# Cross-attention followed by shared and top-two routed expert feed-forward layers

A Trainium2 kernel in raw Bass, and a series of changes to it. Each change is traced through the code, then its result is given.

The kernel runs three phases, each with its own SBUF tensors, an eight-bank PSUM tensor and semaphores. The attention phase works through 8 batches of 4 token tiles. The shared phase pipelines 32 tiles of 128 tokens through normalisation, a shared gated layer and routing, scatters token and weight pairs, and splits expert weights into high and low halves. The experts phase makes 72 visits: GpSimd gathers rows, the tensor engine transposes and multiplies with three products per split pair, the scalar and vector engines apply the gated activation, and GpSimd scatter-adds the weighted rows. Each engine runs its own instruction stream; counting semaphores and two-slot buffers order them.

## The inputs

The reference program's inputs, by name, type and shape:

~~~text
x: float32 [8, 512, 512]
ctx_1024: float32 [8, 512, 512]
mask_1x1xSxS2_ik0: int32 [1, 1, 512, 512]
L0_xattn_wq: float32 [512, 512]
L0_xattn_wk: float32 [512, 64]
L0_xattn_wv: float32 [512, 64]
L0_xattn_wo: float32 [512, 512]
L0_ffn_Wr: float32 [512, 8]
L0_ffn_Wg: float32 [8, 512, 256]
L0_ffn_Wu: float32 [8, 512, 256]
L0_ffn_Wd: float32 [8, 256, 512]
L0_ffn_Sg: float32 [512, 512]
L0_ffn_Su: float32 [512, 512]
L0_ffn_Sd: float32 [512, 512]
L0_ffn_expert_bias: float32 [8]
~~~

## The kernel

This version passes the check below. Parts that the changes do not touch are left out, as marked.

~~~python
import math
from contextlib import ExitStack
import numpy as np
import concourse.bass as bass
from concourse import mybir
F32, F32R, I32, U32 = mybir.dt.float32, mybir.dt.float32r, mybir.dt.int32, mybir.dt.uint32
ALU = mybir.AluOpType
ACT = mybir.ActivationFunctionType
P = 128
B, L, D = 8, 512, 512
TOKENS = B * L
TILES = TOKENS // P
TT = L // P
DC = D // P
H, KVH, DK = 16, 2, 32
REP = H // KVH
KV = KVH * DK
GH = P // DK
HG = H // GH
RING = GH + 2
E, F, FS = 8, 256, 512
FC = F // P
CW = 2 * F + D // FC
VISITS = TOKENS * 2 // P + E
SLOTS = E * TOKENS + (VISITS + 1) * P
NO_TOKEN = 1 << 20
EPS = 1e-5
MASKED = 2.0 ** 100
HUGE = 3.0e38
def alone(eng, passed):
    eng.sem_inc(passed, 1)
def tables(nc):
# ... lines 33 to 41 left out
    def constant(name, array):
        return nc.inline_tensor(array.astype(np.float32), name=name).ap()
    return dict(
# ... lines 45 to 48 left out
        columns=constant("c_columns", np.concatenate([np.arange(P)[:, None], np.tile(np.arange(E), (P, 1))], 1)),
# ... lines 50 to 52 left out
def attention_phase(nc, k, x_rows, ctx_rows, mask, wq, wk, wv, wo, x2_rows):
    with ExitStack() as ctx:
        def sb(name, shape, dt=F32):
            return ctx.enter_context(nc.sbuf_tensor("a_" + name, shape, dt))
# ... lines 57 to 91 left out
        psum = ctx.enter_context(nc.psum_tensor("a_psum", [P, 8, 512], F32))
# ... lines 93 to 99 left out
        s = {n: ctx.enter_context(nc.semaphore("a_" + n)) for n in names.split()}
        x_loaded, ctx_loaded, res_loaded, stored = (
            [ctx.enter_context(nc.semaphore(f"a_{n}{i}")) for i in range(2)] for n in ("x_in", "ctx_in", "x_res", "stored"))
        STATS, XN, XT, Q, KT, WO = ({slot: t for t, slot in enumerate(slots)} for slots in (
            (3, 4, 7, 8), (4, 5, 8, 9), (5, 6, 9, 10), (6, 7, 10, 11), (8, 9, 12, 13), (2, 3, 4, 5)))
        OUT_BANK = 5
        def t_bank(h, c):
            return 2 + (TT * h + c + (h == H - 1)) % 3
        def evacuated_by_act(h, c):
            return c % 2 == 0
        def evacuated(n, act):
            return sum(evacuated_by_act(i // TT, i % TT) == act for i in range(n))
        ET, VT = evacuated(H * TT, True), evacuated(H * TT, False)
# ... lines 113 to 156 left out
        KINDS = {"xT": (TT, 1, "xT_split"), "ctxT": (TT, 1, "ctxT_ready"), "q": (TT, 1, "q_rotated"), "kv": (TT, 1, "kv_read"),
# ... lines 158 to 173 left out
        with nc.Block() as block:
            @block.sync
            def _(sp):
                for i in range(2):
                    sp.sem_inc(stored[i], 16)
                def load_tile(b, t):
                    wait_count(sp, s["xn_ready"], b * TT + (TT + t - 1))
                    sp.dma_start(x_in[:, t % 2], x_rows[b * TT + (TT + t)]).then_inc(x_loaded[t % 2], 16)
                    wait_count(sp, s["ctx_used"], b * TT + (TT + t - 1))
                    sp.dma_start(ctx_in[:, t % 2], ctx_rows[b * TT + (TT + t)]).then_inc(ctx_loaded[t % 2], 16)
                def load_residual(b, t):
                    sp.dma_start(x_res[:, t % 2], x_rows[b * TT + (t - TT)]).then_inc(res_loaded[t % 2], 16)
                def store(b, t):
                    sp.wait_ge(s["x2_ready"], b * TT + (t - TT + 1))
                    sp.dma_start(x2_rows[b * TT + (t - TT)], x2[:, t % 2]).then_inc(stored[t % 2], 16)
                def body(part, b, par):
                    if part == "start":
                        for dst, src in ((ident, k["ident"]), (pick_raw, k["pick"]), (rope_q, k["rope_q"]), (rope_k, k["rope_k"])):
                            sp.dma_start(dst[:], src).then_inc(s["const_in"], 16)
                        load_tile(b, 0)
                        sp.dma_start(probs[:, 0], wq.rearrange("(c p) n -> p c n", p=P)).then_inc(s["wq_in"], 16)
                        sp.dma_start(wkv[:, :, 0:KV], wk.rearrange("(c p) n -> p c n", p=P)).then_inc(s["kv_in"], 16)
                        sp.dma_start(wkv[:, :, KV:2 * KV], wv.rearrange("(c p) n -> p c n", p=P)).then_inc(s["kv_in"], 16)
                        load_tile(b, 1)
                        sp.dma_start(probsT[:, 0].bitcast(I32), mask.rearrange("a b (t p) k -> p (a b t) k", p=P)).then_inc(s["mask_in"], 16)
                        sp.dma_start(probs[:, 1], wo.rearrange("(c p) n -> p c n", p=P)).then_inc(s["wo_in"], 16)
                        load_tile(b, 2)
                        load_tile(b, 3)
                        return
                    if part != "first":
                        load_residual(b, 0)
                        load_residual(b, 1)
                    if part in ("first", "middle"):
                        load_tile(b, 0)
                        load_tile(b, 1)
                    if part != "first":
                        for t in range(TT):
                            store(b, t)
                            if t + 2 < TT:
                                load_residual(b, t + 2)
                    if part in ("first", "middle"):
                        load_tile(b, 2)
                        load_tile(b, 3)
                bodies(sp, body)
                for i in range(2):
                    sp.wait_ge(stored[i], 16 + 16 * B * TT // 2)
            @block.gpsimd
            def _(pool):
                def inverse_root(b, t):
                    pool.wait_ge(s["moments_ready"], upto(b, "xT", t))
                    nc.gpsimd.tensor_tensor(rstd[:], moments[:, 1:2], half[:], ALU.pow).then_inc(s["rstd_ready"], 1)
# ... lines 225 to 363 left out
            def _(pe):
# ... lines 365 to 395 left out
                def project_q(part, b, t, c):
                    if c == 0:
                        pe.wait_ge(s["xT_rounded"], upto(b, "xT", t))
                        pe.wait_ge(s["xT_split"], upto(b, "xT", t))
                        turn(part, b, "q", t)
                    last = product(bank(part, "q", t), xT_hi[:, t % 2, P * c:P * (c + 1)], xT_lo[:, t % 2, P * c:P * (c + 1)], wq_hi, wq_lo, c)
# ... lines 402 to 413 left out
                def scores(part, b, par, h, t):
# ... lines 415 to 419 left out
                    wait_count(pe, s["low_ready"], b * (H * TT) + (TT * h + t - 1))
                    nc.tensor.matmul(psum[:, t % 2], qT[:, h % 2, P * t:P * (t + 1)], kT[:, batch, at // REP], start=True, stop=True).then_inc(s["s_filled"], 1)
                def turn_probs(part, b, h, c):
                    if c == 0:
# ... lines 424 to 427 left out
                    if i >= 0 or part != "first":
                        back, i = (0, i) if i >= 0 else (1, i + H * TT)
                        if evacuated_by_act(i // TT, i % TT):
                            pe.wait_ge(s["t_freed_act"], b * ET + (evacuated(i + 1, True) - back * ET))
                        else:
                            pe.wait_ge(s["t_freed_vec"], b * VT + (evacuated(i + 1, False) - back * VT))
                    four(psum[:, t_bank(h, c)], lambda t: probs[:, h % 2, t, P * c:P * (c + 1)], ident).then_inc(s["t_filled"], 1)
                def weighted(b, par, g, c):
                    if c == 0:
                        pe.wait_ge(s["t_freed_act"], b * ET + evacuated(TT * GH * (g + 1), True))
                        pe.wait_ge(s["t_freed_vec"], b * VT + evacuated(TT * GH * (g + 1), False))
                        wait_count(pe, s["att_ready"], upto(b, "spread", g - 1))
# ... lines 440 to 452 left out
                def spread_inverse(part, b, g):
                    pe.wait_ge(s["inverseT_ready"], upto(b, "inverse", g))
                    nc.tensor.matmul(turn(part, b, "spread", g), pick[:], inverseT[:], start=True, stop=True).then_inc(s["spread_filled"], 1)
                def project_out(part, b, t, c):
                    if c == 0:
# ... lines 458 to 532 left out
            def _(dve):
                def moments_of(b, t):
                    n = upto(b, "xT", t)
                    dve.wait_ge(x_loaded[t % 2], b * 32 + (48 + 16 * (t // 2)))
                    nc.vector.bn_stats(stats[:], x_in[:, t % 2]).then_inc(s["stats_ready"], 1)
                    dve.wait_ge(s["stats_ready"], n)
                    alone(dve, s["passed"])
# ... lines 540 to 544 left out
                def normalise(b, t):
                    n = upto(b, "xT", t)
                    dve.wait_ge(s["rstd_ready"], n)
                    wait_count(dve, s["xT_rounded"], n - 1)
                    nc.vector.tensor_scalar(xn[:], x_in[:, t % 2], moments[:, 0:1], rstd[:, 0:1], ALU.subtract, ALU.mult).then_inc(s["xn_ready"], 1)
                def x_low(part, b, t):
                    dve.wait_ge(s["xT_rounded"], upto(b, "xT", t))
                    nc.vector.tensor_tensor(xT_lo[:, t % 2], bank(part, "xT", t), xT_hi[:, t % 2].bitcast(F32), ALU.subtract).then_inc(s["xT_split"], 1)
                def rotate(src, table, t, heads, cos_part, sin_part):
                    halves = src.rearrange("p (h r d) -> p h r d", h=heads, r=2)
# ... lines 555 to 587 left out
                def invert(b, g):
# ... lines 589 to 593 left out
                    dve.wait_ge(s["inverse_rounded"], n)
                    nc.vector.tensor_tensor(inverse_hl[:, :, 1], inverse[:], inverse_hl[:, :, 0].bitcast(F32), ALU.subtract).then_inc(s["inverse_ready"], 1)
                def scale(b, g):
                    n = upto(b, "spread", g)
# ... lines 598 to 606 left out
                def body(part, b, par):
                    if part == "start":
# ... lines 609 to 613 left out
                        dve.wait_ge(s["wq_rounded"], 1)
                        nc.vector.tensor_tensor(wq_lo[:], probs[:, 0], wq_hi[:].bitcast(F32), ALU.subtract).then_inc(s["weights_split"], 1)
                        x_low(part, b, 0)
                        moments_of(b, 1)
                        normalise(b, 1)
                        for t in range(TT):
                            projected_kv(part, b, par, t)
                            if t == 0:
                                dve.wait_ge(s["wo_rounded"], 1)
                                nc.vector.tensor_tensor(wo_lo[:], probs[:, 1], wo_hi[:].bitcast(F32), ALU.subtract).then_inc(s["weights_split"], 1)
                                dve.wait_ge(s["mask_in"], 16)
                                nc.vector.tensor_scalar(bias[:], probsT[:, 0].bitcast(I32), 0.0, MASKED, ALU.is_equal, ALU.mult).then_inc(s["bias_ready"], 1)
                            projected_q(part, b, t)
                            if t + 1 < TT:
# ... lines 628 to 672 left out
def shared_phase(nc, k, x2_rows, xn_rows, out_rows, wr, sg, su, sd, expert_bias, wg, wu, wd, pairs, halves, tile_table):
    with ExitStack() as ctx:
        def sb(name, shape, dt=F32):
            return ctx.enter_context(nc.sbuf_tensor("b_" + name, shape, dt))
        def sem(name):
            return ctx.enter_context(nc.semaphore("b_" + name))
# ... lines 679 to 704 left out
        psum = ctx.enter_context(nc.psum_tensor("b_psum", [P, 8, 512], F32))
        XT, GATE, UP, DOWN, HT, LOGITS, RANK = 0, 1, 2, 3, 5, 6, 7
# ... lines 707 to 712 left out
        x_loaded, res_loaded, xn_stored, acc_stored, w_loaded, scattered = (
            [sem(f"{n}{i}") for i in range(2)] for n in ("x_in", "x_res", "xn_stored", "acc_stored", "w_in", "scattered"))
        def pipeline(eng, step):
            step(0, 0, True, False)
            with eng.Fori(0, (TILES - 2) // 2) as i:
                step(2 * i + 1, 1, False, False)
                step(2 * i + 2, 0, False, False)
            step(TILES - 1, 1, False, True)
        with nc.Block() as block:
            @block.sync
            def _(sp):
                for i in range(2):
                    sp.sem_inc(xn_stored[i], 16)
                    sp.sem_inc(acc_stored[i], 16)
                def load_x(n, q):
                    sp.wait_ge(s["x_used"], n + 1)
                    sp.dma_start(x_in[:, q], x2_rows[n % TILES]).then_inc(x_loaded[q], 16)
                load_x(0, 0)
                sp.dma_start(ident[:], k["ident"]).then_inc(s["ident_in"], 16)
                sp.dma_start(raw[:, 0], sg.rearrange("(c p) n -> p c n", p=P)).then_inc(s["raw_in0"], 16)
                for dst, src in ((tri, k["tri"]), (ones, k["ones"]), (columns, k["columns"])):
                    sp.dma_start(dst[:], src).then_inc(s["const_in"], 16)
                sp.dma_start(router[:], wr.rearrange("(c p) n -> p c n", p=P)).then_inc(s["wr_in"], 16)
                sp.dma_start(router_bias[:], expert_bias.rearrange("(a e) -> a e", a=1).broadcast_to([P, E])).then_inc(s["bias_in"], 16)
                sp.dma_start(raw[:, 1], su.rearrange("(c p) n -> p c n", p=P)).then_inc(s["raw_in1"], 16)
                load_x(1, 1)
                sp.dma_start(raw[:, 2], sd.rearrange("(c p) n -> p c n", p=P)).then_inc(s["raw_in2"], 16)
                sp.wait_ge(s["clear_ready"], 2)
                sp.dma_start(pairs.rearrange("(p s) w -> p s w", p=P), unused[:]).then_inc(s["slots_clear"], 16)
                wd_quarters = wd.rearrange("e f d -> e (f d)").rearrange("e (p c d) -> e c p d", p=P, c=DC)
                def load_w(n, q):
                    sp.wait_ge(s["w_used"], n + 1)
                    sp.dma_start(w_raw[:, q, 0:F], wg.rearrange("e (c p) f -> (e c) p f", p=P)[n]).then_inc(w_loaded[q], 16)
                    sp.dma_start(w_raw[:, q, F:2 * F], wu.rearrange("e (c p) f -> (e c) p f", p=P)[n]).then_inc(w_loaded[q], 16)
                    sp.dma_start(w_raw[:, q, 2 * F:CW], wd_quarters[n // DC, n % DC]).then_inc(w_loaded[q], 16)
                def step(n, q, first, last):
                    if first:
                        load_w(0, 0)
                    else:
                        sp.wait_ge(s["w_stored"], n * 32)
                        alone(sp, s["passed"])
                    if not last:
                        load_x(n + 2, q)
                        load_w(n + 1, 1 - q)
                    sp.wait_ge(s["res_used"], n + 1)
                    sp.dma_start(x_res[:, q], x2_rows[n]).then_inc(res_loaded[q], 16)
                    sp.wait_ge(s["xn_ready"], n + 1)
                    sp.dma_start(xn_rows[n], xn[:, q]).then_inc(xn_stored[q], 16)
                    sp.wait_ge(s["w_ready"], n + 1)
                    sp.dma_start(halves[n, 0], w_hi[:, q].bitcast(F32)).then_inc(s["w_stored"], 16)
                    sp.dma_start(halves[n, 1], w_lo[:, q].bitcast(F32)).then_inc(s["w_stored"], 16)
                    if not first:
                        sp.wait_ge(s["acc_ready"], n)
                        sp.dma_start(out_rows[n - 1], acc[:, 1 - q]).then_inc(acc_stored[1 - q], 16)
                pipeline(sp, step)
                sp.wait_ge(s["acc_ready"], TILES)
                sp.dma_start(out_rows[TILES - 1], acc[:, 1]).then_inc(acc_stored[1], 16)
                sp.wait_ge(s["table_ready"], 1)
                sp.dma_start(tile_table.rearrange("(p w) -> p w", w=2), table[:]).then_inc(s["table_out"], 16)
                sp.wait_ge(s["table_out"], 16)
                sp.wait_ge(x_loaded[0], 8 * TILES + 16)
                sp.wait_ge(s["w_stored"], 32 * TILES)
                for i in range(2):
                    sp.wait_ge(xn_stored[i], 8 * TILES + 16)
                    sp.wait_ge(acc_stored[i], 8 * TILES + 16)
            @block.gpsimd
            def _(pool):
                pool.sem_inc(s["w_used"], 2)
                pool.sem_inc(s["pair_used"], 2)
                nc.gpsimd.memset(half[:], -0.5).then_inc(s["half_ready"], 1)
                nc.gpsimd.memset(unused[:, :, 0], NO_TOKEN).then_inc(s["clear_ready"], 1)
                nc.gpsimd.memset(unused[:, :, 1], 0).then_inc(s["clear_ready"], 1)
                pool.wait_ge(s["half_ready"], 1)
                def inverse_root(n, q):
                    pool.wait_ge(s["moments_ready"], n + 1)
                    nc.gpsimd.tensor_tensor(rstd[:, q:q + 1], moments[:, 1:2], half[:], ALU.pow).then_inc(s["rstd_ready"], 1)
                def scatter(n, q, first=False):
                    pool.wait_ge(s["pair_ready"], n + 1)
                    alone(pool, s["passed"])
                    for j in range(2):
                        pool.indirect_dma_start(out=pairs, out_offset=bass.IndirectOffsetOnAxis(ap=slot[:, q, j:j + 1], axis=0),
                                                in_=pair[:, q, j], in_offset=None).then_inc(scattered[q], 16)
                    if not first:
                        pool.wait_ge(scattered[1 - q], (n - 1 - (1 - q)) * 16 + 32)
                        pool.sem_inc(s["pair_used"], 1)
                def step(n, q, first=False, last=False):
                    if first:
                        inverse_root(0, 0)
                    if not last:
                        inverse_root(n + 1, 1 - q)
                    pool.wait_ge(w_loaded[q], (n - q) * 24 + 48)
                    alone(pool, s["passed"])
                    nc.gpsimd.tensor_copy(w_hi[:, q], w_raw[:, q]).then_inc(s["pool_step"], 1)
                    pool.wait_ge(s["pool_step"], n + 1)
                    nc.gpsimd.tensor_tensor(w_lo[:, q], w_raw[:, q], w_hi[:, q].bitcast(F32), ALU.subtract).then_inc(s["w_ready"], 1)
                    pool.wait_ge(s["w_ready"], n + 1)
                    pool.sem_inc(s["w_used"], 1)
                step(0, 0, first=True)
                pool.wait_ge(s["slots_clear"], 16)
                step(1, 1)
                scatter(0, 0, first=True)
                with pool.Fori(0, (TILES - 2) // 2) as i:
                    step(2 * i + 2, 0)
                    scatter(2 * i + 1, 1)
                    step(2 * i + 3, 1)
                    scatter(2 * i + 2, 0)
                scatter(TILES - 1, 1)
                for i in range(2):
                    pool.wait_ge(scattered[i], 16 * TILES)
            @block.scalar
            def _(act):
                def x_high(n):
                    act.wait_ge(s["xT_filled"], n + 1)
                    nc.scalar.activation(xT[:], psum[:, XT], ACT.Copy).then_inc(s["xT_copied"], 1)
                    act.wait_ge(s["xT_copied"], n + 1)
                    nc.scalar.activation(xT_hi[:], xT[:], ACT.Copy).then_inc(s["xT_rounded"], 1)
                def round_weights(hi, at):
                    act.wait_ge(s[f"raw_in{at}"], 16)
                    nc.scalar.activation(hi[:], raw[:, at], ACT.Copy).then_inc(s["rounded"], 1)
                def hidden_high(n):
                    act.wait_ge(s["hT_filled"], n + 1)
                    nc.scalar.activation(hT_hi[:], psum[:, HT], ACT.Copy).then_inc(s["hT_rounded"], 1)
                def route(n):
                    act.wait_ge(s["gap_ready"], n + 1)
                    nc.scalar.activation(e_gap[:], gap[:], ACT.Exp).then_inc(s["e_gap_ready"], 1)
                def step(n, q, first, last):
                    if first:
                        round_weights(sg_hi, 0)
                        x_high(0)
                        round_weights(su_hi, 1)
                        round_weights(sd_hi, 2)
                    else:
                        hidden_high(n - 1)
                    act.wait_ge(s["gate_filled"], n + 1)
                    nc.scalar.activation(act_half[:], psum[:, GATE], ACT.Tanh, scale=0.5).then_inc(s["squashed"], 1)
                    if not last:
                        x_high(n + 1)
                    route(n)
                pipeline(act, step)
                hidden_high(TILES - 1)
            @block.tensor
            def _(pe):
                pe.wait_ge(s["ident_in"], 16)
                def x_transposes(n, q):
                    pe.wait_ge(s["xn_ready"], n + 1)
                    if not isinstance(n, int) or n > 0:
                        pe.wait_ge(s["xT_copied"], n)
                    for c in range(DC):
                        last = nc.tensor.transpose(psum[:, XT, P * c:P * (c + 1)], xn[:, q, P * c:P * (c + 1)], ident[:])
                    last.then_inc(s["xT_filled"], 1)
# ... lines 863 to 869 left out
                def down(n, q):
                    pe.wait_ge(s["hT_rounded"], n + 1)
                    pe.wait_ge(s["hT_split"], n + 1)
                    pe.wait_ge(s["res_used"], n + 1)
                    product(psum[:, DOWN + q], hT_hi, hT_lo, sd_hi, sd_lo).then_inc(s["down_filled"], 1)
                def rank(n):
                    pe.wait_ge(s["picked_ready"], n + 1)
                    nc.tensor.matmul(psum[:, RANK, 0:E], tri[:], picked[:], start=True, stop=False)
                    nc.tensor.matmul(psum[:, RANK, 0:E], ones[:], counted[:], start=False, stop=True).then_inc(s["rank_filled"], 1)
                def step(n, q, first, last):
                    if first:
                        x_transposes(0, 0)
                        pe.wait_ge(s["split"], 1)
                    else:
                        rank(n - 1)
                    pe.wait_ge(s["xT_rounded"], n + 1)
                    pe.wait_ge(s["xT_split"], n + 1)
                    product(psum[:, GATE], xT_hi, xT_lo, sg_hi, sg_lo).then_inc(s["gate_filled"], 1)
                    if first:
                        pe.wait_ge(s["consts_ready"], 1)
                        pe.wait_ge(s["split"], 3)
                        pe.wait_ge(s["wr_in"], 16)
                    product(psum[:, UP], xT_hi, xT_lo, su_hi, su_lo).then_inc(s["up_filled"], 1)
                    pe.wait_ge(s["xT_copied"], n + 1)
                    for c in range(DC):
                        mm = nc.tensor.matmul(psum[:, LOGITS, 0:E], xT[:, P * c:P * (c + 1)], router[:, c], start=(c == 0), stop=(c == DC - 1))
                    mm.then_inc(s["logits_filled"], 1)
                    if not last:
                        x_transposes(n + 1, 1 - q)
                    if not first:
                        down(n - 1, 1 - q)
                    pe.wait_ge(s["hidden_ready"], n + 1)
                    for c in range(DC):
                        mm = nc.tensor.transpose(psum[:, HT, P * c:P * (c + 1)], hidden[:, P * c:P * (c + 1)], ident[:])
                    mm.then_inc(s["hT_filled"], 1)
                pipeline(pe, step)
                rank(TILES - 1)
                down(TILES - 1, 1)
                pe.wait_ge(s["pair_ready"], TILES)
                nc.tensor.matmul(psum[:, RANK, 0:E], ones[:], counted[:], start=True, stop=True).then_inc(s["counts_filled"], 1)
            @block.vector
            def _(dve):
# ... lines 912 to 919 left out
                def moments_of(n, q):
                    dve.wait_ge(x_loaded[q], per_slot(n, q))
                    then(nc.vector.bn_stats(stats[:], x_in[:, q]))
                    alone(dve, s["passed"])
                    then(nc.vector.bn_aggr(moments[:], stats[:]))
                    nc.vector.tensor_scalar(moments[:, 1:2], moments[:, 1:2], EPS, None, ALU.add).then_inc(s["moments_ready"], 1)
                def normalise(n, q):
                    dve.wait_ge(s["rstd_ready"], n + 1)
                    dve.wait_ge(xn_stored[q], per_slot(n, q))
                    nc.vector.tensor_scalar(xn[:, q], x_in[:, q], moments[:, 0:1], rstd[:, q:q + 1], ALU.subtract, ALU.mult).then_inc(s["xn_ready"], 1)
                    dve.wait_ge(s["xn_ready"], n + 1)
                    dve.sem_inc(s["x_used"], 1)
                def split_weights(lo, hi, at):
                    dve.wait_ge(s["rounded"], at + 1)
                    nc.vector.tensor_tensor(lo[:], raw[:, at], hi[:].bitcast(F32), ALU.subtract).then_inc(s["split"], 1)
                def per_slot(n, q):
                    return (n - q) * 8 + 16
                def x_low(n):
                    dve.wait_ge(s["xT_rounded"], n + 1)
                    nc.vector.tensor_tensor(xT_lo[:], xT[:], xT_hi[:].bitcast(F32), ALU.subtract).then_inc(s["xT_split"], 1)
                def hidden_low(n):
                    dve.wait_ge(s["hT_rounded"], n + 1)
                    nc.vector.tensor_tensor(hT_lo[:], psum[:, HT], hT_hi[:].bitcast(F32), ALU.subtract).then_inc(s["hT_split"], 1)
                def add(n, q):
                    dve.wait_ge(s["down_filled"], n + 1)
                    dve.wait_ge(res_loaded[q], per_slot(n, q))
                    dve.wait_ge(acc_stored[q], per_slot(n, q))
                    nc.vector.tensor_tensor(acc[:, q], psum[:, DOWN + q], x_res[:, q], ALU.add).then_inc(s["acc_ready"], 1)
                    dve.wait_ge(s["acc_ready"], n + 1)
                    dve.sem_inc(s["res_used"], 1)
                def choose(n):
# ... lines 951 to 953 left out
                    then(nc.vector.max(best[:], logits[:]))
                    nc.vector.tensor_tensor(gap[:], best[:, 1:2], best[:, 0:1], ALU.subtract).then_inc(s["gap_ready"], 1)
                    then(nc.vector.max_index(best_at[:], best[:], logits[:]))
                    then(nc.vector.tensor_copy(best_f[:], best_at[:, 0:2]))
# ... lines 958 to 960 left out
                def assign(n, q):
# ... lines 962 to 968 left out
                    then(nc.vector.scalar_tensor_tensor(slot_f[:], best_f[:], float(TOKENS), place[:], ALU.mult, ALU.add))
                    dve.wait_ge(s["pair_used"], n + 1)
                    nc.vector.tensor_copy(slot[:, q], slot_f[:])
                    nc.vector.tensor_copy(pair[:, q, :, 0], token[:].broadcast_to([P, 2]))
# ... lines 973 to 976 left out
                def step(n, q, first, last):
                    if first:
                        moments_of(0, 0)
                        normalise(0, 0)
                        split_weights(sg_lo, sg_hi, 0)
                        x_low(0)
                        moments_of(1, 1)
                        split_weights(su_lo, su_hi, 1)
                        normalise(1, 1)
                        split_weights(sd_lo, sd_hi, 2)
                        dve.wait_ge(s["const_in"], 48)
                        dve.wait_ge(s["bias_in"], 16)
                        nc.vector.memset(counted[:], 0.0)
                        then(nc.vector.tensor_copy(token[:], columns[:, 0:1]))
                        nc.vector.memset(best_f[:], 0.0).then_inc(s["consts_ready"], 1)
                    else:
                        hidden_low(n - 1)
                        if not last:
                            normalise(n + 1, 1 - q)
                    dve.wait_ge(s["squashed"], n + 1)
                    then(nc.vector.scalar_tensor_tensor(act_half[:], act_half[:], 1.0, psum[:, GATE], ALU.add, ALU.mult))
                    if not first:
                        assign(n - 1, 1 - q)
                    dve.wait_ge(s["up_filled"], n + 1)
                    nc.vector.scalar_tensor_tensor(hidden[:], act_half[:], 0.5, psum[:, UP], ALU.mult, ALU.mult).then_inc(s["hidden_ready"], 1)
                    if not last:
                        x_low(n + 1)
                    choose(n)
                    if not first:
                        add(n - 1, 1 - q)
                    if not last:
                        moments_of(n + 2, q)
# ... lines 1009 to 1036 left out
                then(nc.vector.scalar_tensor_tensor(table_f[:, 1:2], table_f[:, 0:1], float(TOKENS), table_f[:, 2:3], ALU.mult, ALU.add))
                nc.vector.tensor_copy(table[:], table_f[:, 0:2]).then_inc(s["table_ready"], 1)
def experts_phase(nc, k, xn_rows, out, halves, pairs, tile_table):
    with ExitStack() as ctx:
        def sb(name, shape, dt=F32):
            return ctx.enter_context(nc.sbuf_tensor("e_" + name, shape, dt))
        def sem(name):
            return ctx.enter_context(nc.semaphore("e_" + name))
        CHUNKS = E * DC
        w_hi, w_lo = sb("w_hi", [P, CHUNKS, CW], F32R), sb("w_lo", [P, CHUNKS, CW], F32R)
        ident = sb("ident", [P, P])
        table = sb("table", [1, 2 * P], I32)
        pairs_sb = sb("pairs", [P, VISITS + 1, 2], I32)
        take, current = sb("take", [P, 2], I32), sb("current", [P, 2, 2], I32)
        x = sb("x", [P, 2, D])
        xT_hi, xT_lo = sb("xT_hi", [P, D], F32R), sb("xT_lo", [P, D], F32R)
        hidden = sb("hidden", [P, F])
        hT_hi, hT_lo = sb("hT_hi", [P, F], F32R), sb("hT_lo", [P, F], F32R)
        y = sb("y", [P, D])
        psum = ctx.enter_context(nc.psum_tensor("e_psum", [P, 8, 512], F32))
        XT, GATE_UP, HT, DOWN = 0, 1, 3, 4
        names = "const_in table_in w_in cleared pair_in take_ready current_ready x_used xT_filled xT_rounded xT_split gate_filled squashed vec_step "
        names += "hidden_ready hT_filled hT_rounded hT_split down_filled y_ready y_used added passed"
        s = {n: sem(n) for n in names.split()}
        x_in = [sem(f"x_in{i}") for i in range(2)]
        def pipeline(eng, step):
            step(0, 0, True, False)
            with eng.Fori(0, (VISITS - 2) // 2) as i:
                step(2 * i + 1, 1, False, False)
                step(2 * i + 2, 0, False, False)
            step(VISITS - 1, 1, False, True)
        def per_slot(n, q):
            return (n - q) * 8 + 16
        with nc.Block() as block:
            @block.sync
            def _(sp):
                sp.dma_start(ident[:], k["ident"]).then_inc(s["const_in"], 16)
                sp.dma_start(table[:], tile_table.rearrange("(a n) -> a n", a=1)).then_inc(s["table_in"], 16)
                sp.wait_ge(s["table_in"], 16)
                for e in range(E):
                    for i, w in enumerate((w_hi, w_lo)):
                        sp.dma_start(w[:, DC * e:DC * (e + 1)].bitcast(F32), halves[DC * e:DC * (e + 1), i].rearrange("c p n -> p c n")).then_inc(s["w_in"], 16)
                    with sp.Fori(VISITS // E * e, VISITS // E * (e + 1) + (e == E - 1)) as n:
                        row = sp.value_load(table[0:1, bass.ds(2 * n + 1, 1)], min_val=0, max_val=SLOTS - P)
                        sp.dma_start(pairs_sb[:, bass.ds(n, 1)], pairs[bass.ds(row, P)].unsqueeze(1)).then_inc(s["pair_in"], 16)
                        sp.wait_ge(s["pair_in"], 16 * n + 16)
                        alone(sp, s["passed"])
                    sp.wait_ge(s["w_in"], 32 * (e + 1))
            @block.gpsimd
            def _(pool):
                pool.wait_ge(s["cleared"], 1)
                def fetch(n, q):
                    pool.wait_ge(s["pair_in"], 16 * n + 16)
                    alone(pool, s["passed"])
                    pool.wait_ge(s["x_used"], n + 1)
                    alone(pool, s["passed"])
                    nc.gpsimd.tensor_copy(take[:, q:q + 1], pairs_sb[:, bass.ds(n, 1), 0]).then_inc(s["take_ready"], 1)
                    pool.wait_ge(s["take_ready"], n + 1)
                    alone(pool, s["passed"])
                    pool.indirect_dma_start(out=x[:, q], out_offset=None, in_=xn_rows, in_offset=bass.IndirectOffsetOnAxis(ap=take[:, q:q + 1], axis=0),
                                            bounds_check=TOKENS - 1, oob_is_err=False).then_inc(x_in[q], 16)
                def give(n, q):
                    pool.wait_ge(s["y_ready"], n + 2)
                    alone(pool, s["passed"])
                    pool.indirect_dma_start(out=out, out_offset=bass.IndirectOffsetOnAxis(ap=current[:, q, 0:1], axis=0), in_=y[:], in_offset=None,
                                            bounds_check=TOKENS - 1, oob_is_err=False, compute_op=ALU.add).then_inc(s["added"], 16)
                    pool.wait_ge(s["added"], 16 * n + 16)
                    pool.sem_inc(s["y_used"], 1)
                    alone(pool, s["passed"])
                def step(n, q, first, last):
                    if first:
                        fetch(0, 0)
                        fetch(1, 1)
                    if not last:
                        fetch(n + 2, q)
                    nc.gpsimd.tensor_copy(current[:, q], pairs_sb[:, bass.ds(n, 1)].rearrange("p a w -> p (a w)")).then_inc(s["current_ready"], 1)
                    if not first:
                        give(n - 1, 1 - q)
                pool.sem_inc(s["y_used"], 1)
                pipeline(pool, step)
                give(VISITS - 1, 1)
                pool.wait_ge(x_in[0], per_slot(VISITS, 0))
            @block.scalar
            def _(act):
                act.sem_inc(s["y_ready"], 1)
                def x_high(n):
                    act.wait_ge(s["xT_filled"], n + 1)
                    nc.scalar.activation(xT_hi[:], psum[:, XT], ACT.Copy).then_inc(s["xT_rounded"], 1)
                def weigh(n, q):
                    act.wait_ge(s["down_filled"], n + 1)
                    act.wait_ge(s["current_ready"], n + 1)
                    act.wait_ge(s["y_used"], n + 1)
                    nc.scalar.activation(y[:], psum[:, DOWN], ACT.Copy, scale=current[:, q, 1:2].bitcast(F32)).then_inc(s["y_ready"], 1)
                def step(n, q, first, last):
                    if first:
                        x_high(0)
                    act.wait_ge(s["gate_filled"], n + 1)
                    nc.scalar.activation(hidden[:], psum[:, GATE_UP, 0:F], ACT.Tanh, scale=0.5).then_inc(s["squashed"], 1)
                    if not first:
                        weigh(n - 1, 1 - q)
                    if not last:
                        x_high(n + 1)
                    act.wait_ge(s["hT_filled"], n + 1)
                    nc.scalar.activation(hT_hi[:], psum[:, HT, 0:F], ACT.Copy).then_inc(s["hT_rounded"], 1)
                pipeline(act, step)
                weigh(VISITS - 1, 1)
            @block.tensor
            def _(pe):
                pe.wait_ge(s["const_in"], 16)
                pe.wait_ge(s["table_in"], 16)
                def x_transposes(n, q):
                    pe.wait_ge(x_in[q], per_slot(n, q))
                    for c in range(DC):
                        last = nc.tensor.transpose(psum[:, XT, P * c:P * (c + 1)], x[:, q, P * c:P * (c + 1)], ident[:])
                    last.then_inc(s["xT_filled"], 1)
                def expert_of(n):
                    return pe.value_load(table[0:1, bass.ds(2 * n, 1)], min_val=0, max_val=E - 1)
                def three(out, lh, ll, rh, rl, start, stop):
                    nc.tensor.matmul(out, lh, rh, start=start, stop=False)
                    nc.tensor.matmul(out, lh, rl, start=False, stop=False)
                    return nc.tensor.matmul(out, ll, rh, start=False, stop=stop)
                def down(n, e):
                    pe.wait_ge(s["hT_rounded"], n + 1)
                    pe.wait_ge(s["hT_split"], n + 1)
                    pe.wait_ge(s["y_ready"], n + 1)
                    for j in range(FC):
                        at = bass.ds(DC * e + FC * j, FC)
                        last = three(psum[:, DOWN], hT_hi[:, P * j:P * (j + 1)], hT_lo[:, P * j:P * (j + 1)],
                                     w_hi[:, at, 2 * F:CW], w_lo[:, at, 2 * F:CW], j == 0, j == FC - 1)
                    last.then_inc(s["down_filled"], 1)
                def step(n, q, first, last):
                    if first:
                        x_transposes(0, 0)
                    e = expert_of(n)
                    pe.wait_ge(s["w_in"], 32 * e + 32)
                    pe.wait_ge(s["xT_rounded"], n + 1)
                    pe.wait_ge(s["xT_split"], n + 1)
                    for c in range(DC):
                        at = bass.ds(DC * e + c, 1)
                        mm = three(psum[:, GATE_UP], xT_hi[:, P * c:P * (c + 1)], xT_lo[:, P * c:P * (c + 1)],
                                   w_hi[:, at, 0:2 * F], w_lo[:, at, 0:2 * F], c == 0, c == DC - 1)
                    mm.then_inc(s["gate_filled"], 1)
                    if not first:
                        down(n - 1, expert_of(n - 1))
                    if not last:
                        x_transposes(n + 1, 1 - q)
                    pe.wait_ge(s["hidden_ready"], n + 1)
                    for j in range(FC):
                        mm = nc.tensor.transpose(psum[:, HT, P * j:P * (j + 1)], hidden[:, j:F:FC], ident[:])
                    mm.then_inc(s["hT_filled"], 1)
                pipeline(pe, step)
                down(VISITS - 1, expert_of(VISITS - 1))
            @block.vector
            def _(dve):
                nc.vector.memset(x[:], 0.0).then_inc(s["cleared"], 1)
                dve.sem_inc(s["x_used"], 2)
                def x_low(n):
                    dve.wait_ge(s["xT_rounded"], n + 1)
                    dve.sem_inc(s["x_used"], 1)
                    nc.vector.tensor_tensor(xT_lo[:], psum[:, XT], xT_hi[:].bitcast(F32), ALU.subtract).then_inc(s["xT_split"], 1)
                def step(n, q, first, last):
                    if first:
                        x_low(0)
                    dve.wait_ge(s["squashed"], n + 1)
                    nc.vector.scalar_tensor_tensor(hidden[:], hidden[:], 1.0, psum[:, GATE_UP, 0:F], ALU.add, ALU.mult).then_inc(s["vec_step"], 1)
                    dve.wait_ge(s["vec_step"], n + 1)
                    nc.vector.scalar_tensor_tensor(hidden[:], hidden[:], 0.5, psum[:, GATE_UP, F:2 * F], ALU.mult, ALU.mult).then_inc(s["hidden_ready"], 1)
                    if not last:
                        x_low(n + 1)
                    dve.wait_ge(s["hT_rounded"], n + 1)
                    nc.vector.tensor_tensor(hT_lo[:], psum[:, HT, 0:F], hT_hi[:].bitcast(F32), ALU.subtract).then_inc(s["hT_split"], 1)
                pipeline(dve, step)
ROUTE_STEPS = 28
def build(nc, x, ctx, mask, wq, wk, wv, wo, wr, wg, wu, wd, sg, su, sd, expert_bias, out):
    def scratch(name, shape, dt=F32):
        return nc.dram_tensor(name, shape, dt, kind="Internal").ap()
    def tiles(rows):
        return rows.rearrange("(t p) d -> t p d", p=P)
    x2, xn = scratch("x2_rows", (TOKENS, D)), scratch("xn_rows", (TOKENS, D))
# ... lines 1216 to 1222 left out
_INS = ["x", "ctx_1024", "mask_1x1xSxS2_ik0"] + [f"L0_xattn_{n}" for n in ("wq", "wk", "wv", "wo")]
_INS += [f"L0_ffn_{n}" for n in ("Wr", "Wg", "Wu", "Wd", "Sg", "Su", "Sd", "expert_bias")]
def kernel(**inputs):
# ... lines 1226 to 1231 left out
    for name in _INS:
        a = _np.ascontiguousarray(inputs[name])
        arrays[f"in_{name}"] = a
        args.append(nc.dram_tensor(f"in_{name}", a.shape, _mybir.dt.from_np(a.dtype), kind="ExternalInput").ap())
    out = nc.dram_tensor("out_0", (B, L, D), _mybir.dt.float32, kind="ExternalOutput").ap()
# ... lines 1237 to 1239 left out
~~~

## The check

Each version is built for the chip and then run in the instruction-level simulator with its race detector on. The run must end, and the outputs must be finite and agree with the reference within bounds. A version can fail by a data race (a PSUM bank conflict among them), a semaphore race, a deadlock, NaN or inf, wrong values, a read of memory that it has not written, or a refusal by the build. The simulator fills memory that was never written with NaN and refuses most reads of bytes that still belong to an earlier tile.

## Change 1, to the kernel above

~~~diff
--- before.py
+++ after.py
@@ -1043,10 +1043,11 @@
         def sem(name):
             return ctx.enter_context(nc.semaphore("e_" + name))
         CHUNKS = E * DC
+        PER_EXPERT = 2 * DC * 16
         w_hi, w_lo = sb("w_hi", [P, CHUNKS, CW], F32R), sb("w_lo", [P, CHUNKS, CW], F32R)
         ident = sb("ident", [P, P])
         table = sb("table", [1, 2 * P], I32)
-        pairs_sb = sb("pairs", [P, VISITS + 1, 2], I32)
+        pairs_sb = sb("pairs", [P, VISITS, 2], I32)
         take, current = sb("take", [P, 2], I32), sb("current", [P, 2, 2], I32)
         x = sb("x", [P, 2, D])
         xT_hi, xT_lo = sb("xT_hi", [P, D], F32R), sb("xT_lo", [P, D], F32R)
@@ -1072,16 +1073,29 @@
             def _(sp):
                 sp.dma_start(ident[:], k["ident"]).then_inc(s["const_in"], 16)
                 sp.dma_start(table[:], tile_table.rearrange("(a n) -> a n", a=1)).then_inc(s["table_in"], 16)
-                sp.wait_ge(s["table_in"], 16)
-                for e in range(E):
+                def load_weights(e, c):
                     for i, w in enumerate((w_hi, w_lo)):
-                        sp.dma_start(w[:, DC * e:DC * (e + 1)].bitcast(F32), halves[DC * e:DC * (e + 1), i].rearrange("c p n -> p c n")).then_inc(s["w_in"], 16)
-                    with sp.Fori(VISITS // E * e, VISITS // E * (e + 1) + (e == E - 1)) as n:
+                        sp.dma_start(w[:, DC * e + c].bitcast(F32), halves[DC * e + c, i]).then_inc(s["w_in"], 16)
+                def load_pairs(start, end):
+                    with sp.Fori(start, end) as n:
                         row = sp.value_load(table[0:1, bass.ds(2 * n + 1, 1)], min_val=0, max_val=SLOTS - P)
                         sp.dma_start(pairs_sb[:, bass.ds(n, 1)], pairs[bass.ds(row, P)].unsqueeze(1)).then_inc(s["pair_in"], 16)
                         sp.wait_ge(s["pair_in"], 16 * n + 16)
                         alone(sp, s["passed"])
-                    sp.wait_ge(s["w_in"], 32 * (e + 1))
+                load_weights(0, 0)
+                load_weights(0, 1)
+                sp.wait_ge(s["table_in"], 16)
+                load_pairs(0, 2)
+                load_weights(0, 2)
+                load_weights(0, 3)
+                load_pairs(2, VISITS // E)
+                sp.wait_ge(s["w_in"], PER_EXPERT)
+                for e in range(1, E):
+                    tiles = VISITS // E * e
+                    for c in range(DC):
+                        load_weights(e, c)
+                        load_pairs(tiles + 2 * c, tiles + (2 * c + 2 if c + 1 < DC else VISITS // E))
+                        sp.wait_ge(s["w_in"], PER_EXPERT * e + 32 * (c + 1))
             @block.gpsimd
             def _(pool):
                 pool.wait_ge(s["cleared"], 1)
@@ -1100,22 +1114,33 @@
                     alone(pool, s["passed"])
                     pool.indirect_dma_start(out=out, out_offset=bass.IndirectOffsetOnAxis(ap=current[:, q, 0:1], axis=0), in_=y[:], in_offset=None,
                                             bounds_check=TOKENS - 1, oob_is_err=False, compute_op=ALU.add).then_inc(s["added"], 16)
+                def given(n):
                     pool.wait_ge(s["added"], 16 * n + 16)
                     pool.sem_inc(s["y_used"], 1)
                     alone(pool, s["passed"])
-                def step(n, q, first, last):
-                    if first:
-                        fetch(0, 0)
-                        fetch(1, 1)
-                    if not last:
-                        fetch(n + 2, q)
+                def current_pairs(n, q):
                     nc.gpsimd.tensor_copy(current[:, q], pairs_sb[:, bass.ds(n, 1)].rearrange("p a w -> p (a w)")).then_inc(s["current_ready"], 1)
-                    if not first:
-                        give(n - 1, 1 - q)
+                def step(n, q, fetches=True, goes_on=True):
+                    give(n, q)
+                    if fetches:
+                        fetch(n + 4, q)
+                    given(n)
+                    if goes_on:
+                        current_pairs(n + 2, q)
                 pool.sem_inc(s["y_used"], 1)
-                pipeline(pool, step)
-                give(VISITS - 1, 1)
-                pool.wait_ge(x_in[0], per_slot(VISITS, 0))
+                fetch(0, 0)
+                fetch(1, 1)
+                current_pairs(0, 0)
+                current_pairs(1, 1)
+                fetch(2, 0)
+                fetch(3, 1)
+                with pool.Fori(0, (VISITS - 4) // 2) as i:
+                    step(2 * i, 0)
+                    step(2 * i + 1, 1)
+                step(VISITS - 4, 0, fetches=False)
+                step(VISITS - 3, 1, fetches=False)
+                step(VISITS - 2, 0, fetches=False, goes_on=False)
+                step(VISITS - 1, 1, fetches=False, goes_on=False)
             @block.scalar
             def _(act):
                 act.sem_inc(s["y_ready"], 1)
~~~

The experts phase loads weights one chunk at a time between shorter `load_pairs` loops, drops the spare `pairs_sb` entry, and reorders the pool engine's fetching and scattering. Two things are to be checked: whether the tensor engine's wait on `w_in` implies that every chunk of expert `e` in `w_hi` and `w_lo` has landed, and whether `fetch(n + 4, q)` can get its `x_used` count before `given(n)` raises `y_used`.

`load_weights(e, c)` issues two DMAs of +16, so a chunk adds 32 to `w_in` and an expert's four chunks add 128. The tensor engine still runs `pe.wait_ge(s["w_in"], 32 * e + 32)`, which is 32 for `e` = 0, one chunk's worth, and then reads chunks 0 to 3.

Chunks 0 and 1 are issued ahead of `load_pairs(0, 2)`, and visit 0's rows depend on pair load 0. The Trainium skill (DMA: Bandwidth & Descriptors) states that a DMA's increment lands after every earlier write of its engine, and that a 128-partition transfer uses all 16 engines, so the rows' arrival covers those two chunks. Chunk 2 is issued only after `load_pairs(0, 2)`. Nothing that visit 0's gate matmuls await includes it.

`x_used` starts at 2 and `x_low(m)` makes it m + 3, so `fetch(n + 4, q)` needs `x_low(n + 2)`. `give(n, q)` has already seen `weigh(n)` finish, and `x_high(n + 2)` follows with no wait on `y_used`, so that count is reachable. The fault is the weight wait: for c = 2, the matmul reads `w_hi[:, at, 0:2 * F]` while its DMA is unordered against it.

Verdict: it fails with a data race.

Result: the version failed with a data race.

~~~text
RaceCondition: Single-core race (core 0)
READ(e_w_hi) without proper synchronization with prior op WRITE(e_w_hi) that updates e_w_in to 80, but this READ only waited on e_w_in >= 64. The prior op is SDMA packets on HWDGE queue of SP (qSPDynamicHW) engines 0,1,2,3,4,5,6,7,8,9,10,11,12,13,14,15 (#445 on engine 0).
Prior Instruction I-9921 :  SP DMACopy out=[dt.float32@e_w_hi_set+1536:[[24576, 128], [1, 768]]] in=[dt.float32@w_halves_set+393216:[[768, 128], [1, 768]]] queue=qSPDynamicHW mode=Copy oob_is_err=True cce_op=AluOpType.bypass single_packet=False ant_dge_precooked=True  update:S[e_w_in]+=16
[cut]
~~~

## Change 2, to the kernel above

~~~diff
--- before.py
+++ after.py
@@ -750,7 +750,6 @@
                         load_w(0, 0)
                     else:
                         sp.wait_ge(s["w_stored"], n * 32)
-                        alone(sp, s["passed"])
                     if not last:
                         load_x(n + 2, q)
                         load_w(n + 1, 1 - q)
@@ -823,9 +822,8 @@
             def _(act):
                 def x_high(n):
                     act.wait_ge(s["xT_filled"], n + 1)
+                    nc.scalar.activation(xT_hi[:], psum[:, XT], ACT.Copy).then_inc(s["xT_rounded"], 1)
                     nc.scalar.activation(xT[:], psum[:, XT], ACT.Copy).then_inc(s["xT_copied"], 1)
-                    act.wait_ge(s["xT_copied"], n + 1)
-                    nc.scalar.activation(xT_hi[:], xT[:], ACT.Copy).then_inc(s["xT_rounded"], 1)
                 def round_weights(hi, at):
                     act.wait_ge(s[f"raw_in{at}"], 16)
                     nc.scalar.activation(hi[:], raw[:, at], ACT.Copy).then_inc(s["rounded"], 1)
@@ -936,7 +934,7 @@
                     return (n - q) * 8 + 16
                 def x_low(n):
                     dve.wait_ge(s["xT_rounded"], n + 1)
-                    nc.vector.tensor_tensor(xT_lo[:], xT[:], xT_hi[:].bitcast(F32), ALU.subtract).then_inc(s["xT_split"], 1)
+                    nc.vector.tensor_tensor(xT_lo[:], psum[:, XT], xT_hi[:].bitcast(F32), ALU.subtract).then_inc(s["xT_split"], 1)
                 def hidden_low(n):
                     dve.wait_ge(s["hT_rounded"], n + 1)
                     nc.vector.tensor_tensor(hT_lo[:], psum[:, HT], hT_hi[:].bitcast(F32), ALU.subtract).then_inc(s["hT_split"], 1)
~~~

In the shared phase, `x_high` fills `xT_hi` before `xT`, both from PSUM, `x_low` subtracts from PSUM, and the `alone` after the `w_stored` wait goes. Two things are to be checked: whether `x_transposes` refills `psum[:, XT]` only after `x_high`'s second activation and `x_low` have read it, and whether the `w_stored` wait still holds back `load_w` without `alone`.

In step n the tensor engine waits for `xT_split` at n + 1 and for `xT_copied` at n + 1 before it calls `x_transposes(n + 1, 1 - q)`. The first count comes from `x_low(n)`, the second from the second activation of `x_high(n)`. The refill of `psum[:, XT]` therefore follows both reads.

Each sync step issues two stores of +16 on `w_stored`, so n * 32 is everything issued before step n. The wait precedes `load_w(n + 1, 1 - q)` in the same stream; `alone` only raises `passed`. This place holds too.

What remains is the two reads against each other. `XT` is bank 0, all 512 columns on 128 partitions. The scalar engine raises `xT_rounded` after its first read and goes on to read the bank again for `xT`. `x_low(n)` waits only for `xT_rounded`, then reads the same bank on the vector engine. The Trainium skill (PSUM — Partial Sum Buffer) says that two engines on one bank and quadrant collide, reads against reads included. Nothing orders this pair.

Verdict: it fails with a data race.

Result: the version failed with a data race.

~~~text
PsumBankConflict: PSUM bank conflict (core 0): DVE READ(b_psum) and the earlier Activation READ(b_psum) both use PSUM bank 0, partitions 0-31, and nothing orders them: the earlier instruction is Activation instruction #1061 and engine DVE is only synchronized with Activation instructions through #1060. Two engines may not access one 2048-byte PSUM bank within the same 32-partition quadrant at the same time, reads included and whether or not their bytes overlap (here partitions 0-127 on Activation and 0-127 on DVE): the bank is one single-ported RAM per partition and the hardware does not arbitrate. On trn2 the NEFF runs to completion and NRT reports TRAINIUM_NC_ERROR_TYPE_PSUM_COLLISION (NRT_EXEC_COMPLETED_WITH_ERR, code 1004), a colliding read can return corrupted data and a colliding Activation or DVE write is mostly dropped; measured for every pairing of a PE write, an Activation read or write and a DVE read or write in one block, clean across quadrants and across banks. Order the two with a semaphore wait, or put them on different banks. (neuron-cc's scheduler fences such pairs, in a pass concourse does not run; Tile serializes the accesses to each PSUM bank.)
[cut]
~~~

## Change 3, to the kernel above

~~~diff
--- before.py
+++ after.py
@@ -750,7 +750,6 @@
                         load_w(0, 0)
                     else:
                         sp.wait_ge(s["w_stored"], n * 32)
-                        alone(sp, s["passed"])
                     if not last:
                         load_x(n + 2, q)
                         load_w(n + 1, 1 - q)
@@ -936,7 +935,7 @@
                     return (n - q) * 8 + 16
                 def x_low(n):
                     dve.wait_ge(s["xT_rounded"], n + 1)
-                    nc.vector.tensor_tensor(xT_lo[:], xT[:], xT_hi[:].bitcast(F32), ALU.subtract).then_inc(s["xT_split"], 1)
+                    nc.vector.tensor_tensor(xT_lo[:], psum[:, XT], xT_hi[:].bitcast(F32), ALU.subtract).then_inc(s["xT_split"], 1)
                 def hidden_low(n):
                     dve.wait_ge(s["hT_rounded"], n + 1)
                     nc.vector.tensor_tensor(hT_lo[:], psum[:, HT], hT_hi[:].bitcast(F32), ALU.subtract).then_inc(s["hT_split"], 1)
~~~

In the shared phase, `x_low` takes its first operand from `psum[:, XT]` instead of `xT`, and the sync engine's `alone` after the `w_stored` wait is removed. Two things are to be checked: whether the `w_stored` wait by itself still orders the stores of `w_hi` and `w_lo` before their reuse, and whether `x_transposes` overwrites `psum[:, XT]` only after `x_low` has read it.

Every sync step issues two stores, +32 on `w_stored`, so at the start of step n exactly 32n have been issued. `sp.wait_ge(s["w_stored"], n * 32)` is the full count, and the stores of steps 0 to n - 1 have landed. The wait holds the issuing sequencer, and `load_w(n + 1, 1 - q)` comes after it. GpSimd next rewrites `w_hi[:, 1 - q]` and `w_lo[:, 1 - q]` in its step n + 1, after the full `w_loaded` count of that load: three DMAs, 48 per load. The store of tile n - 1 from that slot is thus complete. `alone` merely raised `passed` behind the wait.

`x_low(n)` waits for `xT_rounded` at n + 1. The scalar engine raises it after `act.wait_ge(s["xT_copied"], n + 1)`, and its second activation reads `xT` in SBUF, so its read of bank 0 has finished before the vector engine's begins.

The tensor engine calls `x_transposes(n + 1, 1 - q)` in step n, behind `pe.wait_ge(s["xT_split"], n + 1)`, which `x_low(n)` raises on completion. Bank 0 has one user at a time.

Verdict: it passes the check.

Result: the version passed the check.

## Change 4, to the kernel above

~~~diff
--- before.py
+++ after.py
@@ -1100,22 +1100,33 @@
                     alone(pool, s["passed"])
                     pool.indirect_dma_start(out=out, out_offset=bass.IndirectOffsetOnAxis(ap=current[:, q, 0:1], axis=0), in_=y[:], in_offset=None,
                                             bounds_check=TOKENS - 1, oob_is_err=False, compute_op=ALU.add).then_inc(s["added"], 16)
+                def given(n):
                     pool.wait_ge(s["added"], 16 * n + 16)
                     pool.sem_inc(s["y_used"], 1)
                     alone(pool, s["passed"])
-                def step(n, q, first, last):
-                    if first:
-                        fetch(0, 0)
-                        fetch(1, 1)
-                    if not last:
-                        fetch(n + 2, q)
+                def current_pairs(n, q):
                     nc.gpsimd.tensor_copy(current[:, q], pairs_sb[:, bass.ds(n, 1)].rearrange("p a w -> p (a w)")).then_inc(s["current_ready"], 1)
-                    if not first:
-                        give(n - 1, 1 - q)
+                def step(n, q, fetches=True, goes_on=True):
+                    give(n, q)
+                    if fetches:
+                        fetch(n + 4, q)
+                    given(n)
+                    if goes_on:
+                        current_pairs(n + 2, q)
                 pool.sem_inc(s["y_used"], 1)
-                pipeline(pool, step)
-                give(VISITS - 1, 1)
-                pool.wait_ge(x_in[0], per_slot(VISITS, 0))
+                fetch(0, 0)
+                fetch(1, 1)
+                current_pairs(0, 0)
+                current_pairs(1, 1)
+                fetch(2, 0)
+                fetch(3, 1)
+                with pool.Fori(0, (VISITS - 4) // 2) as i:
+                    step(2 * i, 0)
+                    step(2 * i + 1, 1)
+                step(VISITS - 4, 0, fetches=False)
+                step(VISITS - 3, 1, fetches=False)
+                step(VISITS - 2, 0, fetches=False, goes_on=False)
+                step(VISITS - 1, 1, fetches=False, goes_on=False)
             @block.scalar
             def _(act):
                 act.sem_inc(s["y_ready"], 1)
@@ -1132,10 +1143,10 @@
                         x_high(0)
                     act.wait_ge(s["gate_filled"], n + 1)
                     nc.scalar.activation(hidden[:], psum[:, GATE_UP, 0:F], ACT.Tanh, scale=0.5).then_inc(s["squashed"], 1)
+                    if not last:
+                        x_high(n + 1)
                     if not first:
                         weigh(n - 1, 1 - q)
-                    if not last:
-                        x_high(n + 1)
                     act.wait_ge(s["hT_filled"], n + 1)
                     nc.scalar.activation(hT_hi[:], psum[:, HT, 0:F], ACT.Copy).then_inc(s["hT_rounded"], 1)
                 pipeline(act, step)
@@ -1176,10 +1187,10 @@
                         mm = three(psum[:, GATE_UP], xT_hi[:, P * c:P * (c + 1)], xT_lo[:, P * c:P * (c + 1)],
                                    w_hi[:, at, 0:2 * F], w_lo[:, at, 0:2 * F], c == 0, c == DC - 1)
                     mm.then_inc(s["gate_filled"], 1)
+                    if not last:
+                        x_transposes(n + 1, 1 - q)
                     if not first:
                         down(n - 1, expert_of(n - 1))
-                    if not last:
-                        x_transposes(n + 1, 1 - q)
                     pe.wait_ge(s["hidden_ready"], n + 1)
                     for j in range(FC):
                         mm = nc.tensor.transpose(psum[:, HT, P * j:P * (j + 1)], hidden[:, j:F:FC], ident[:])
~~~

In the experts phase, the pool engine fetches the next rows between `give` and `given`, while `x_high` moves ahead of `weigh` and `x_transposes` ahead of `down`. Two things are to be checked: whether the `x_used` count that `fetch(n + 4, q)` awaits is reachable before `given(n)` raises `y_used`, and whether `x_high` and `x_low` have finished with `psum[:, XT]` when the earlier `x_transposes` writes it.

`x_used` starts at 2 and `x_low(m)` makes it m + 3. `fetch(n + 4, q)` awaits n + 5, so it needs `x_low(n + 2)`. Before it, `give(n, q)` waits for `y_ready` at n + 2, which `weigh(n)` supplies. On the scalar engine, step n + 1 now runs `x_high(n + 2)` ahead of `weigh(n)`, so `xT_rounded` already stands at n + 3. The vector engine's step n + 1 needs `squashed` at n + 2, from the Tanh ahead of both. No wait on this path needs the `y_used` that `given(n)` raises. For `x_used`, the opening fetches 2 and 3 need only `x_low(0)` and `x_low(1)`, which precede any `weigh`.

In step n the tensor engine waits for `xT_rounded` and `xT_split` at n + 1 before the gate matmuls. These say that `x_high(n)` and `x_low(n)` have finished reading `psum[:, XT]`. `x_transposes(n + 1, 1 - q)` still stands after those waits; only its place relative to `down` moves, and `down` uses banks other than `XT`. `x_high(n + 1)` overwrites `xT_hi` after `gate_filled` at n + 1, when both its readers are done.

Verdict: it passes the check.

Result: the version passed the check.

## Change 5, on top of change 4

~~~diff
--- before.py
+++ after.py
@@ -1046,7 +1046,7 @@
         w_hi, w_lo = sb("w_hi", [P, CHUNKS, CW], F32R), sb("w_lo", [P, CHUNKS, CW], F32R)
         ident = sb("ident", [P, P])
         table = sb("table", [1, 2 * P], I32)
-        pairs_sb = sb("pairs", [P, VISITS + 1, 2], I32)
+        pairs_sb = sb("pairs", [P, VISITS, 2], I32)
         take, current = sb("take", [P, 2], I32), sb("current", [P, 2, 2], I32)
         x = sb("x", [P, 2, D])
         xT_hi, xT_lo = sb("xT_hi", [P, D], F32R), sb("xT_lo", [P, D], F32R)
@@ -1072,15 +1072,24 @@
             def _(sp):
                 sp.dma_start(ident[:], k["ident"]).then_inc(s["const_in"], 16)
                 sp.dma_start(table[:], tile_table.rearrange("(a n) -> a n", a=1)).then_inc(s["table_in"], 16)
-                sp.wait_ge(s["table_in"], 16)
-                for e in range(E):
-                    for i, w in enumerate((w_hi, w_lo)):
-                        sp.dma_start(w[:, DC * e:DC * (e + 1)].bitcast(F32), halves[DC * e:DC * (e + 1), i].rearrange("c p n -> p c n")).then_inc(s["w_in"], 16)
-                    with sp.Fori(VISITS // E * e, VISITS // E * (e + 1) + (e == E - 1)) as n:
+                def load_weights(e, w, i):
+                    sp.dma_start(w[:, DC * e:DC * (e + 1)].bitcast(F32), halves[DC * e:DC * (e + 1), i].rearrange("c p n -> p c n")).then_inc(s["w_in"], 16)
+                def load_pairs(start, end):
+                    with sp.Fori(start, end) as n:
                         row = sp.value_load(table[0:1, bass.ds(2 * n + 1, 1)], min_val=0, max_val=SLOTS - P)
                         sp.dma_start(pairs_sb[:, bass.ds(n, 1)], pairs[bass.ds(row, P)].unsqueeze(1)).then_inc(s["pair_in"], 16)
                         sp.wait_ge(s["pair_in"], 16 * n + 16)
                         alone(sp, s["passed"])
+                load_weights(0, w_hi, 0)
+                sp.wait_ge(s["table_in"], 16)
+                load_pairs(0, 2)
+                load_weights(0, w_lo, 1)
+                load_pairs(2, VISITS // E)
+                sp.wait_ge(s["w_in"], 32)
+                for e in range(1, E):
+                    load_weights(e, w_hi, 0)
+                    load_weights(e, w_lo, 1)
+                    load_pairs(VISITS // E * e, VISITS // E * (e + 1))
                     sp.wait_ge(s["w_in"], 32 * (e + 1))
             @block.gpsimd
             def _(pool):
~~~

In the experts phase, `pairs_sb` loses its spare entry, and the first expert's `w_lo` load moves behind the first two pair loads. Two things are to be checked: whether `w_in` at `32 * e + 32` means that both `w_hi` and `w_lo` of expert `e` have landed, and whether every index into `pairs_sb` stays below `VISITS` and is loaded before use.

An expert has two loads of +16 on `w_in`, one for `w_hi` and one for `w_lo`, each covering four chunks. Expert 0's two are split by `load_pairs(0, 2)`, yet `sp.wait_ge(s["w_in"], 32)` stands before expert 1's first load. For later experts `sp.wait_ge(s["w_in"], 32 * (e + 1))` stands before the next. No increment of expert e + 1 exists until the count is 32e + 32, so the tensor engine's `32 * e + 32` needs both full increments of expert `e` and all earlier ones.

`VISITS` is 72 and `VISITS // E` is 9. The loops load entries 0 to 1, 2 to 8, then 9e to 9e + 8 up to 71, each index once. GpSimd's loop runs n from 0 to 67, so `fetch(n + 4, q)` ends at 71, and `current_pairs(n + 2, q)` ends at 71 in `step(VISITS - 3, 1, fetches=False)`.

Each pair load is awaited before the next is issued, so `pair_in` at 16n + 16 means entries 0 to n have landed. `fetch(n, q)` awaits that, and `current_pairs` for an entry always follows its `fetch` on GpSimd.

Verdict: it passes the check.

Result: the version passed the check.

## Change 6, on top of change 5

~~~diff
--- before.py
+++ after.py
@@ -1043,6 +1043,7 @@
         def sem(name):
             return ctx.enter_context(nc.semaphore("e_" + name))
         CHUNKS = E * DC
+        PER_EXPERT = 2 * DC * 16
         w_hi, w_lo = sb("w_hi", [P, CHUNKS, CW], F32R), sb("w_lo", [P, CHUNKS, CW], F32R)
         ident = sb("ident", [P, P])
         table = sb("table", [1, 2 * P], I32)
@@ -1072,25 +1073,29 @@
             def _(sp):
                 sp.dma_start(ident[:], k["ident"]).then_inc(s["const_in"], 16)
                 sp.dma_start(table[:], tile_table.rearrange("(a n) -> a n", a=1)).then_inc(s["table_in"], 16)
-                def load_weights(e, w, i):
-                    sp.dma_start(w[:, DC * e:DC * (e + 1)].bitcast(F32), halves[DC * e:DC * (e + 1), i].rearrange("c p n -> p c n")).then_inc(s["w_in"], 16)
+                def load_weights(e, c):
+                    for i, w in enumerate((w_hi, w_lo)):
+                        sp.dma_start(w[:, DC * e + c].bitcast(F32), halves[DC * e + c, i]).then_inc(s["w_in"], 16)
                 def load_pairs(start, end):
                     with sp.Fori(start, end) as n:
                         row = sp.value_load(table[0:1, bass.ds(2 * n + 1, 1)], min_val=0, max_val=SLOTS - P)
                         sp.dma_start(pairs_sb[:, bass.ds(n, 1)], pairs[bass.ds(row, P)].unsqueeze(1)).then_inc(s["pair_in"], 16)
                         sp.wait_ge(s["pair_in"], 16 * n + 16)
                         alone(sp, s["passed"])
-                load_weights(0, w_hi, 0)
+                load_weights(0, 0)
+                load_weights(0, 1)
                 sp.wait_ge(s["table_in"], 16)
                 load_pairs(0, 2)
-                load_weights(0, w_lo, 1)
+                load_weights(0, 2)
+                load_weights(0, 3)
                 load_pairs(2, VISITS // E)
-                sp.wait_ge(s["w_in"], 32)
+                sp.wait_ge(s["w_in"], PER_EXPERT)
                 for e in range(1, E):
-                    load_weights(e, w_hi, 0)
-                    load_weights(e, w_lo, 1)
-                    load_pairs(VISITS // E * e, VISITS // E * (e + 1))
-                    sp.wait_ge(s["w_in"], 32 * (e + 1))
+                    tiles = VISITS // E * e
+                    for c in range(DC):
+                        load_weights(e, c)
+                        load_pairs(tiles + 2 * c, tiles + (2 * c + 2 if c + 1 < DC else VISITS // E))
+                        sp.wait_ge(s["w_in"], PER_EXPERT * e + 32 * (c + 1))
             @block.gpsimd
             def _(pool):
                 pool.wait_ge(s["cleared"], 1)
@@ -1184,11 +1189,7 @@
                         last = three(psum[:, DOWN], hT_hi[:, P * j:P * (j + 1)], hT_lo[:, P * j:P * (j + 1)],
                                      w_hi[:, at, 2 * F:CW], w_lo[:, at, 2 * F:CW], j == 0, j == FC - 1)
                     last.then_inc(s["down_filled"], 1)
-                def step(n, q, first, last):
-                    if first:
-                        x_transposes(0, 0)
-                    e = expert_of(n)
-                    pe.wait_ge(s["w_in"], 32 * e + 32)
+                def gate_up(n, e):
                     pe.wait_ge(s["xT_rounded"], n + 1)
                     pe.wait_ge(s["xT_split"], n + 1)
                     for c in range(DC):
@@ -1196,14 +1197,26 @@
                         mm = three(psum[:, GATE_UP], xT_hi[:, P * c:P * (c + 1)], xT_lo[:, P * c:P * (c + 1)],
                                    w_hi[:, at, 0:2 * F], w_lo[:, at, 0:2 * F], c == 0, c == DC - 1)
                     mm.then_inc(s["gate_filled"], 1)
+                def weights_there(e):
+                    pe.wait_ge(s["w_in"], PER_EXPERT * e + PER_EXPERT)
+                def step(n, q, first, last):
+                    if first:
+                        x_transposes(0, 0)
+                        e = expert_of(0)
+                        weights_there(e)
+                        gate_up(0, e)
                     if not last:
                         x_transposes(n + 1, 1 - q)
+                        e = expert_of(n + 1)
+                        weights_there(e)
                     if not first:
                         down(n - 1, expert_of(n - 1))
                     pe.wait_ge(s["hidden_ready"], n + 1)
                     for j in range(FC):
                         mm = nc.tensor.transpose(psum[:, HT, P * j:P * (j + 1)], hidden[:, j:F:FC], ident[:])
                     mm.then_inc(s["hT_filled"], 1)
+                    if not last:
+                        gate_up(n + 1, e)
                 pipeline(pe, step)
                 down(VISITS - 1, expert_of(VISITS - 1))
             @block.vector
~~~

The experts phase loads weights chunk by chunk among the pair loads, and the tensor engine issues `gate_up` for the next visit at the end of the current step. Two things are to be checked: whether `gate_up(n + 1, e)` writes `psum[:, GATE_UP]` only after visit `n`'s readers have finished, and whether the count in `weights_there(e)` covers every chunk of expert `e`.

Visit n has three readers of `psum[:, GATE_UP]`: the Tanh, which raises `squashed`; the first `scalar_tensor_tensor`, which waits for `squashed` and raises `vec_step`; and the second, which waits for `vec_step` and raises `hidden_ready` to n + 1. The tensor engine awaits that count before the `HT` transposes, and `gate_up(n + 1, e)` follows them, so all three reads are over. The Trainium skill (TensorE: Matmul & The Clock Gate) has matmuls complete in program order, so `gate_filled` at n + 2 also means the transposes have read `hidden` before the next Tanh overwrites it. `gate_up(n + 1, e)` awaits `x_high(n + 1)` and `x_low(n + 1)`, which need the transposes issued earlier in the step and visit n's gate.

A chunk adds 32 to `w_in`, an expert 128. The sync engine awaits 128 before expert 1's loads, and `PER_EXPERT * e + 32 * (c + 1)` after each later chunk. The count `PER_EXPERT * e + PER_EXPERT` therefore needs all eight DMAs of expert `e`. The pair loops of 2, 2, 2 and 3 cover its nine entries.

Verdict: it passes the check.

Result: the version passed the check.
